# A change to a kernel

A Trainium2 kernel in raw Bass. Each change is traced through the code before it is run; then its result is given, and at the end why.

## The inputs

The reference program's inputs, by name, type and shape:

~~~text
x: float32 [8, 128, 128]
ctx_1024: float32 [8, 128, 128]
L0_attn_c_attn_w: float32 [384, 128]
L0_attn_c_attn_b: float32 [384]
L0_attn_q2l_w: float32 [32, 8]
L0_attn_q2l_b: float32 [32]
L0_attn_kv2l_w: float32 [32, 8]
L0_attn_kv2l_b: float32 [32]
L0_attn_l2o_w: float32 [8, 32]
L0_attn_l2o_b: float32 [8]
L0_attn_wqk_w: float32 [32, 32]
L0_attn_wqk_b: float32 [32]
L0_attn_cproj_w: float32 [128, 128]
L0_attn_cproj_b: float32 [128]
L0_xattn_wq_w: float32 [128, 128]
L0_xattn_wq_b: float32 [128]
L0_xattn_wk_w: float32 [128, 128]
L0_xattn_wk_b: float32 [128]
L0_xattn_wv_w: float32 [128, 128]
L0_xattn_wv_b: float32 [128]
L0_xattn_wo_w: float32 [128, 128]
L0_xattn_wo_b: float32 [128]
L0_ffn_Win: float32 [128, 64]
L0_ffn_bin_: float32 [64]
L0_ffn_W1: float32 [64, 16]
L0_ffn_b1: float32 [64, 16]
L0_ffn_W2: float32 [64, 16]
L0_ffn_b2: float32 [64]
L0_ffn_Wout: float32 [64, 128]
L0_ffn_bout: float32 [128]
L1_attn_pos_phases: float32 [2048, 128]
L1_attn_Wpv: float32 [128, 128]
L1_attn_bpv: float32 [128]
L1_attn_Wk: float32 [128, 128]
L1_attn_bk: float32 [128]
L1_attn_Wkv: float32 [128, 128]
L1_attn_bkv: float32 [128]
L1_attn_Wg1: float32 [256, 128]
L1_attn_bg1: float32 [128]
L1_attn_Wg2: float32 [128, 1]
L1_attn_bg2: float32 [1]
L1_attn_Wb1: float32 [128, 64]
L1_attn_bb1: float32 [64]
L1_attn_Wb2: float32 [64, 2]
L1_attn_bb2: float32 [2]
L1_attn_ln_g: float32 [128]
L1_attn_ln_b: float32 [128]
L1_attn_Wo: float32 [128, 128]
L1_attn_bo: float32 [128]
L1_xattn_wq: float32 [128, 128]
L1_xattn_bq: float32 [128]
L1_xattn_wk: float32 [128, 128]
L1_xattn_bk: float32 [128]
L1_xattn_wv: float32 [128, 128]
L1_xattn_bv: float32 [128]
L1_xattn_wo: float32 [128, 128]
L1_xattn_bo: float32 [128]
L1_ffn_W1: float32 [512, 128]
L1_ffn_b1: float32 [512]
L1_ffn_W2: float32 [128, 512]
L1_ffn_b2: float32 [128]
L2_attn_Wi: float32 [128, 128]
L2_attn_bi: float32 [128]
L2_attn_Wh: float32 [128, 128]
L2_attn_bh: float32 [128]
L2_xattn_WQ: float32 [128, 128]
L2_xattn_WK: float32 [128, 128]
L2_xattn_WV: float32 [128, 128]
L2_xattn_Wout: float32 [128, 128]
L2_xattn_p_param: float32 [128]
L2_xattn_shift: float32 [128]
L2_ffn_Wg: float32 [8, 128]
L2_ffn_W1: float32 [8, 512, 128]
L2_ffn_b1: float32 [8, 512]
L2_ffn_Wo: float32 [128, 256]
L2_ffn_bo: float32 [128]
L3_attn_Wq: float32 [128, 128]
L3_attn_Wk: float32 [128, 128]
L3_attn_Wv: float32 [128, 128]
L3_attn_Wo: float32 [128, 128]
L3_xattn_Wq: float32 [128, 128]
L3_xattn_bq: float32 [128]
L3_xattn_Wk: float32 [128, 128]
L3_xattn_bk: float32 [128]
L3_xattn_Wv: float32 [128, 128]
L3_xattn_bv: float32 [128]
L3_xattn_Wo: float32 [128, 128]
L3_xattn_bo: float32 [128]
L3_ffn_w_gate: float32 [512, 128]
L3_ffn_w_up: float32 [512, 128]
L3_ffn_w_down: float32 [128, 512]
~~~

## The kernel

This version passes the check below. Parts that the changes do not touch are left out, as marked.

~~~python
from contextlib import ExitStack
import numpy as np
import concourse.bass as bass
from concourse import mybir
ALU = mybir.AluOpType
ACT = mybir.ActivationFunctionType
AXIS_X = mybir.AxisListType.X
F32 = mybir.dt.float32
BF16 = mybir.dt.bfloat16
B, T, D = 8, 128, 128
H, HD = 16, 8
HH = H // 2
# ... lines 13 to 56 left out
    def step(self, name):
        assert self.names[self.n] == name, (self.names[self.n], name)
        self.n += 1
        return 1
    def after(self, name):
        return self.base + self.names.index(name) + 1
def build(nc, packs, x_dram, ctx_dram, out_dram):
    with ExitStack() as ctx:
# ... lines 65 to 106 left out
        mask16 = sb("mask16", [128, T], BF16)
# ... lines 108 to 116 left out
        psum = ctx.enter_context(nc.psum_tensor("psum", [128, 8, 512], F32))
        ident = W("C", "identity")
        pe_done, act_done, vec_done, pool_done = (sem(x) for x in ("pe_done", "act_done", "vec_done", "pool_done"))
        P, A, V, G = Steps(), Steps(), Steps(), Steps()
# ... lines 121 to 147 left out
        def bank(n, width=512, rows=128):
# ... lines 149 to 214 left out
        LN = dict(pe=["xT0", "xT1"], act=["root", "xnT0", "xnT1"], vec=["stats", "aggr", "rstd", "xn0", "xn1"])
        def ln_vector(vec, source, target, again=""):
# ... lines 217 to 248 left out
        def keep_busy(pe, n, count):
            for _ in range(count):
                pe.matmul(by_batch(n), ident16[:], over_batches(ident16[:], HB), start=True, stop=True)
        def ln_tensor(pe, busy=14):
            keep_busy(pe, 1, busy)
# ... lines 254 to 294 left out
        bias16 = flat(contextT[:]).bitcast(BF16)
        peaks, p_inv = small[:, 20], small[:, 21, 0:1]
        p_abs, p_sign, p_used, p_moved = (small[:, 16 + j, 0:1] for j in range(4))
        mean_v, mean_z = S(4), S(5)
        turns, red, absolute = (S(6)[:, j] for j in range(3))
        late_half = flat(S(9)[:, HB:B]).bitcast(BF16)
        normed_halves = normedT_padded[:].rearrange("p b t -> p (b t)")[:, 0:B * T].bitcast(BF16)
        stack_at = lambda j: flat_all(scratch[:, j:j + 4]).bitcast(BF16).rearrange("p (q b t) -> p q b t", q=HH, b=B)
        ahead_copies = [(m, slot) for m in range(PARTS) for slot in KEY_PARTS if KEY_PARTS[slot] == m]
        ahead = {
            "L0": dict(n=0, full=S(8), stack=stack_at(10), table=mean_values, parts=(
                ternary["L3"][:, 0:2].rearrange("p a f -> p (a f)"), ternary["L1"][:].rearrange("p a f -> p (a f)"), late_half)),
            "L1": dict(n=1, full=S(17), stack=stack_at(4), table=values, parts=(
                normed_halves[:, 0:B * T], normed_halves[:, B * T:2 * B * T], flat(S(16)[:, HB:B]).bitcast(BF16))),
            "L2": dict(n=2, full=S(19), stack=stack_at(4), table=mean_values, parts=(
                flat(S(16)).bitcast(BF16)[:, 0:B * T], flat(S(16)).bitcast(BF16)[:, B * T:2 * B * T],
                flat(S(18)[:, 0:HB]).bitcast(BF16))),
            "L3": dict(n=3, full=S(14), stack=stack_at(10), table=mean_values, parts=(
                flat(S(15)).bitcast(BF16)[:, 0:B * T], flat(S(15)).bitcast(BF16)[:, B * T:2 * B * T], late_half)),
        }
        def ahead_count(pack, m):
            return PARTS * ahead[pack]["n"] + m + 1
        def as_rows(part):
            return part.rearrange("p (b t) -> p b t", b=B)
        def high_ahead(engine, pack):
            home = ahead[pack]
            engine.tensor_copy(home["parts"][0], flat(home["full"])).then_inc(parts_ahead, 1)
        def rest_ahead(pool, pack):
            home = ahead[pack]
            pool.wait_ge(parts_ahead, ahead_count(pack, 0))
            pool.tensor_tensor(flat(home["full"]), flat(home["full"]), home["parts"][0], ALU.subtract).then_inc(
                pool_done, G.step("ahead_rest"))
        def low_ahead(pool, pack):
            home = ahead[pack]
            pool.wait_ge(parts_ahead, ahead_count(pack, 1))
            pool.tensor_tensor(home["parts"][2], flat(home["full"]), home["parts"][1], ALU.subtract).then_inc(parts_ahead, 1)
        def values_ahead(pool, pack, wait):
            table, vb = head_values(ahead[pack]["table"]), W(pack, "xv_b").rearrange("p (q t d) -> p q t d", t=2, d=HD)
            pool.wait_ge(act_done, A.after(wait))
            for b in range(B):
                last = pool.tensor_tensor(table[:, b], table[:, b], vb, ALU.add)
            last.then_inc(pool_done, G.step("ahead_values"))
        def constant_rows(queue, stack, constant):
            return queue.dma_start(stack[PEAK_SLOT::SLOTS].rearrange("r q b t -> r (q b t)"),
                                   constant[:].unsqueeze(1).broadcast_to([128, B, T]))
        def ones_ahead(queue, pack):
            constant_rows(queue, ahead[pack]["stack"], minus_ones).then_inc(keys_ahead, 16)
        def stack_ahead(queue, pack, copies):
            for m, slot in copies:
                queue.wait_ge(parts_ahead, ahead_count(pack, m))
                queue.dma_start(ahead[pack]["stack"][slot::SLOTS], as_rows(ahead[pack]["parts"][m])).then_inc(
                    keys_ahead, 16)
        def stacked_attention(pack, q, k, scale, q_b=None, k_b=None, wv=None, vb=None, ob=None, values=values,
                              self_attention=False, mask=None, keep=None, bias=None, prepare=False):
            made = [] if wv is None else ["v0", "v1"]
            source = normedT if self_attention else contextT
            n = stages_so_far["all"]
            done = B * n
            done_biased, done_masked = B * stages_so_far["biased"], B * stages_so_far["masked"]
            stages_so_far["all"] += 1
            stages_so_far["biased"] += bias is not None
            stages_so_far["masked"] += mask is not None
            ctx_all = normed
            early = not self_attention
            key_stack = own_stack if self_attention else ahead[pack]["stack"]
            grouped = mask is None and bias is None
            direct = 2
            def placed(b):
                return 16 * (len(range(direct + (direct + b) % 2, B, 2)) * n + (b - direct) // 2 + 1)
            done_grouped = B * stages_so_far["grouped"]
            done_turned = done - done_grouped
            stages_so_far["grouped"] += grouped
            sums, n_mats = small[:, 0], len(ternary_weights)
            c1, c2 = 6.28125, float(2 * np.pi - 6.28125)
            plan(pe=[*(["wsum", "mean"] if prepare else []), *LN["pe"], "q0", "q1"] if early else
                 [*LN["pe"], "q0", "q1", "k", *made, "ahead_k", "ahead_v0", "ahead_v1"],
                 act=([*LN["act"], "qhigh0",
                      *(["mean", "p_abs", "p_sign", "ln", "exp"] if prepare else [])] if early else
                      [*LN["act"], "qhigh0", "khigh"]),
                 vec=([*LN["vec"], *(["wclip", "wrec", "rows0", "rows1", "rows2", "rows3"] if prepare else []),
# ... lines 375 to 382 stand in the diff
                return act.copy(out, source) if bias is None else act.activation(out, source, ACT.Identity, bias=bias)
            def rest(vec, out, source, bias, high):
                return vec.scalar_tensor_tensor(out=out, in0=source, scalar=0.0 if bias is None else bias, in1=high,
                                                op0=ALU.add, op1=ALU.subtract)
            def sums_bank(b):
                return 6 + b % 2 if grouped else 6
            def peaks_bank(b):
                return 6 + b % 2 if grouped and b != 2 else 7
            def tile_of(stack, t, p, b):
                return stack[TILE * t:TILE * t + TILE, p, b]
            def stack_keys_of(queue, m, h, slots):
                if m == 0:
                    queue.wait_ge(act_done, A.after("khigh"))
                elif m == 1:
                    queue.wait_ge(vec_done, V.after("kmid"))
                else:
                    queue.wait_ge(pool_done, G.after("klow"))
                for slot in slots:
                    if KEY_PARTS[slot] == m:
                        queue.dma_start(key_stack[slot::SLOTS, :, HB * h:HB * h + HB], half(key_parts[:, m], h)).then_inc(
                            keys_stacked_second if h else keys_stacked, 16)
            def stack_queries_of(queue, m, h, slots):
                if m == 0 and h == 0:
                    queue.wait_ge(act_done, A.after("qhigh0"))
                else:
                    queue.wait_ge(vec_done, V.after(f"{('qhigh', 'qmid', 'qlow')[m]}{h}"))
                for slot in slots:
                    if QUERY_PARTS[slot] == m:
                        queue.dma_start(query_stack[slot::SLOTS, :, HB * h:HB * h + HB],
                                        half(query_parts[:, m], h)).then_inc(queries_stacked[h], 16)
            def stack_copies(queue, query_slots, key_slots):
                for h in range(2):
                    for m in range(PARTS):
                        stack_queries_of(queue, m, h, query_slots)
                        if not early:
                            stack_keys_of(queue, m, h, key_slots)
            with nc.Block() as block:
                @block.sync
                def _(sync):
                    sync.wait_ge(vec_done, V.after("aggr"))
                    constant_rows(sync, query_stack, zeros).then_inc(queries_stacked[0], 16)
                    if not early:
                        constant_rows(sync, key_stack, minus_ones).then_inc(keys_stacked, 16)
                    stack_copies(sync, (0, 1, 5, 4), (0, 2, 3))
                    if not early:
                        ones_ahead(sync, "L3")
                    for b in range(direct, B):
                        sync.wait_ge(peaks_copied, done + b + 1)
                        sync.dma_start(query_stack[PEAK_SLOT::SLOTS, :, b], peaksT[:, b % 2]).then_inc(
                            peaks_placed[b % 2], 16)
                        if not early:
                            at = TERMS * (b - direct) // (B - direct)
                            stack_ahead(sync, "L3", ahead_copies[at:TERMS * (b + 1 - direct) // (B - direct)])
                @block.tensor
                def _(pe):
                    def k_product():
                        for h in range(2):
                            last = pe.matmul(bank(4 + h), k, half(source, h), start=True, stop=True)
                        last.then_inc(pe_done, P.step("k"))
                    def v_product():
                        for h in range(len(made)):
                            for i in range(HB):
                                last = pe.matmul(by_batch(2 + h)[:, i], source[:, HB * h + i], wv, start=True, stop=True)
                            last.then_inc(pe_done, P.step(f"v{h}"))
                    def products_ahead():
                        for h in range(2):
                            last = pe.matmul(bank(h), W("L3", "xk"), half(contextT, h), start=True, stop=True)
                        last.then_inc(pe_done, P.step("ahead_k"))
                        for h in range(2):
                            pe.wait_ge(vec_done, V.after(f"v{h}"))
                            for i in range(HB):
                                last = pe.matmul(by_batch(2 + h)[:, i], contextT[:, HB * h + i], W("L3", "xv"), start=True,
                                                 stop=True)
                            last.then_inc(pe_done, P.step(f"ahead_v{h}"))
                    def scores(b, h):
                        if b == 0 and h == 0:
                            if early:
                                pe.wait_ge(keys_ahead, 16 * (TERMS + 1) * (ahead[pack]["n"] + 1))
                            else:
                                pe.wait_ge(keys_stacked, 16 * (TERMS + 1))
                        if b == HB and h == 0 and not early:
                            pe.wait_ge(keys_stacked_second, 16 * TERMS)
                        if b == 0 and h == 0:
                            if not early:
                                pe.wait_ge(vec_done, V.after("ahead_k"))
                            pe.wait_ge(act_done, A.after("xnT1"))
                            if mask is not None:
                                pe.wait_ge(vec_done, V.after("mask16"))
# ... lines 471 to 476 left out
                        elif h == 1 and not early:
                            pe.wait_ge(vec_done, V.after("ahead_v1"))
                        elif h == 1 and output["here"] is not None:
                            pe.wait_ge(vec_done, V.after("added1"))
                        for t in range(2):
                            if mask is not None:
                                pe.matmul(by_batch(2 * h + t), ident16[:], over_batches(mask16[:], HB), start=True, stop=False)
# ... lines 484 to 486 left out
                        alone = mask is None and bias is None
# ... lines 488 to 497 left out
                        if b >= 4:
                            pe.wait_ge(sums_taken if grouped else results_made, done + b - 3)
                        pe.matmul(psum[0:128, peaks_bank(b), 2 * T:3 * T], peak_parts[:], ident16[:], start=True,
                                  stop=True).then_inc(peaks_turned, 1)
                    def turned(b, h):
                        if h == 0 and b < direct:
                            pe.wait_ge(peaks_copied, done + b + 1)
                        elif h == 0:
                            pe.wait_ge(peaks_placed[b % 2], placed(b))
                        if b or h:
                            if bias is None:
                                pe.wait_ge(half_probs, 2 * (done + b) + h)
                            else:
                                pe.wait_ge(turned_biased, 2 * (done_biased + b) + h)
                        else:
                            pe.wait_ge(vec_done, V.after("clear"))
                            if prepare:
                                pe.wait_ge(act_done, A.after("mean"))
                        by_product = mask is not None and h == 1
                        if by_product:
                            for t in range(2):
                                pe.matmul(by_batch(4 + t), mask16[:], over_batches(ident16[:], HB), start=True, stop=False)
                        for i in range(HB):
                            for t in range(2):
                                last = pe.matmul(by_batch(4 + t)[:, i],
                                                 tile_of(key_stack, t, HB * h + i, b),
                                                 tile_of(query_stack, t, HB * h + i, b),
                                                 start=not by_product and (b >= direct or i == 0),
                                                 stop=b >= direct and (not by_product or i == HB - 1))
                        if b < direct:
                            for i in range(HB):
                                for t in range(2):
                                    tile, pair = slice(TILE * t, TILE * t + PARTS * HH), HB * h + i
                                    last = pe.matmul(by_batch(4 + t)[:, i],
                                                     peak_rows[tile, pair:pair + 1].broadcast_to([PARTS * HH, T]),
                                                     peaksT[tile, b % 2], start=False, stop=i == HB - 1)
                        last.then_inc(turned_made, 1)
                    def weigh(b, h):
                        if h == 0 and grouped:
                            if b >= 2:
                                pe.wait_ge(sums_taken, done + b - 1)
                            pe.wait_ge(peaks_copied, done + min(b + 3 if b else 2, B))
                        elif h == 0 and b:
                            pe.wait_ge(sums_taken, done + b)
                        if mask is None or h == 1:
                            pe.wait_ge(half_probs, 2 * (done + b) + h + 1)
                        else:
                            pe.wait_ge(first_half_kept, done_masked + b + 1)
                        for t in range(2):
                            for i in range(HB):
                                last = pe.matmul(psum[LAT * i:LAT * i + 2 * (HD + 1), sums_bank(b), h * T:(h + 1) * T],
                                                 values[:, b, 2 * i + h if grouped else HB * h + i, (HD + 1) * t:(HD + 1) * (t + 2)],
                                                 probsT[:, HH * h + HB * t + i], start=t == 0, stop=t == 1)
                        last.then_inc(half_summed, 1)
                    def turn_sums(b):
                        pe.wait_ge(sums_taken, done + b + 1)
                        pe.wait_ge(peaks_copied, done + min(b + 4, B))
                        if b:
                            pe.wait_ge(results_made, done + b)
                        for h in range(2):
                            last = pe.transpose(by_batch(7)[:, h], small_sums[:, h], ident)
                        last.then_inc(sums_turned, 1)
                    pe.wait_ge(loaded["L0_rest" if pack == "L0" else pack], 16)
                    out_tensor(pe)
                    if prepare:
                        pe.wait_ge(weights_summed, 1)
                        pe.matmul(bank(7, n_mats), ones[:, 0:128], sums[:, 0:n_mats], start=True, stop=True).then_inc(
                            pe_done, P.step("wsum"))
                        for h in range(2):
                            last = pe.matmul(bank(4 + h), W("L0", "mean_v"), half(contextT, h), start=True, stop=True)
                        last.then_inc(pe_done, P.step("mean"))
                    ln_tensor(pe)
                    for h in range(2):
                        pe.wait_ge(act_done, A.after(f"xnT{h}"))
                        if prepare and h == 1:
                            pe.wait_ge(vec_done, V.after("wclip"))
                        pe.matmul(bank(6 + h), q, half(normedT, h), start=True, stop=True).then_inc(
                            pe_done, P.step(f"q{h}"))
                    if not early:
                        k_product()
# ... lines 578 to 586 stand in the diff
                    turn_peaks(0)
                    turned(0, 0)
                    scores(2, 0)
                    turn_peaks(1)
                    turned(0, 1)
                    scores(2, 1)
                    weigh(0, 0)
                    scores(3, 0)
                    scores(3, 1)
                    for b in range(1, B):
                        turned(b, 0)
                        if b == 1:
                            turn_peaks(2)
                        if b + 3 < B:
                            scores(b + 3, 0)
                        weigh(b - 1, 1)
                        if b + 2 < B:
                            turn_peaks(b + 2)
                        turned(b, 1)
                        if b + 3 < B:
                            scores(b + 3, 1)
                        if not grouped:
                            turn_sums(b - 1)
                        weigh(b, 0)
                    weigh(B - 1, 1)
                    if not grouped:
                        turn_sums(B - 1)
                @block.scalar
                def _(act):
                    def take_peaks(b):
                        act.wait_ge(peaks_turned, done + b + 1)
                        if b >= direct + 2:
                            act.wait_ge(peaks_placed[b % 2], placed(b - 2))
                        elif b >= 2:
                            act.wait_ge(turned_made, 2 * (done + b) - 2)
                        act.copy(peaksT[0:128, b % 2], psum[0:128, peaks_bank(b), 2 * T:3 * T]).then_inc(
                            peaks_copied, 1)
                    def exponential(b, h):
                        if bias is None:
                            act.wait_ge(turned_made, 2 * (done + b) + h + 1)
                        else:
                            act.wait_ge(turned_biased, 2 * (done_biased + b) + h + 1)
                        if b:
                            act.wait_ge(half_summed, 2 * (done + b) + h - 1)
                        heads = slice(HH * h, HH * h + HH)
                        act.activation(flat(probsT[:, heads]),
                                       banks(4, 2) if bias is None else flat(biased_scores[:, heads]),
                                       ACT.Exp, scale=scale if bias is None else 1.0).then_inc(half_probs, 1)
                    def take_sums(b):
                        act.wait_ge(half_summed, 2 * (done + b) + 2)
                        if b:
                            act.wait_ge(sums_turned, done_turned + b)
                        act.copy(flat(small_sums), bank(6, 2 * T)).then_inc(sums_taken, 1)
                    act.wait_ge(loaded["L0_rest" if pack == "L0" else pack], 16)
                    ln_root(act)
                    if early:
                        act.wait_ge(keys_ahead, 16 * (TERMS + 1) * (ahead[pack]["n"] + 1))
                    ln_scalar(act)
                    act.wait_ge(pe_done, P.after("q0"))
                    part(act, half(query_parts[:, 0], 0), by_batch(6), q_b).then_inc(act_done, A.step("qhigh0"))
                    if not early:
                        act.wait_ge(pe_done, P.after("k"))
                        part(act, key_parts[:, 0], by_batch(4, 2), k_b).then_inc(act_done, A.step("khigh"))
                    stack_copies(act, (3, 2, 7), (4, 1, 5, 7))
                    if prepare:
                        act.wait_ge(pe_done, P.after("mean"))
                        act.activation(mean_v, by_batch(4, 2), ACT.Abs, bias=W("L0", "shift")).then_inc(
                            act_done, A.step("mean"))
                        act.activation(p_abs, W("L0", "p"), ACT.Abs).then_inc(act_done, A.step("p_abs"))
                        act.wait_ge(vec_done, V.after("moved"))
                        act.activation(p_sign, p_moved, ACT.Sign).then_inc(act_done, A.step("p_sign"))
                    act.preload_act_table(ACT.Exp)
                    take_peaks(0)
                    for b in range(B):
                        exponential(b, 0)
                        if b < 2:
                            take_peaks(b + 1)
                        if b and b + 2 < B:
                            take_peaks(b + 2)
                        if b and not grouped:
# ... lines 667 to 678 left out
                def _(pool):
                    if not early:
                        pool.wait_ge(vec_done, V.after("krest"))
                        pool.wait_ge(vec_done, V.after("kmid"))
# ... lines 683 to 687 left out
                    if not early:
                        pool.wait_ge(vec_done, V.after("ahead_k"))
# ... lines 690 to 713 left out
                def _(vec):
                    def key_parts_steps():
                        vec.wait_ge(act_done, A.after("khigh"))
                        rest(vec, key_rest, by_batch(4, 2), k_b, key_parts[:, 0]).then_inc(vec_done, V.step("krest"))
                        vec.wait_ge(vec_done, V.after("krest"))
                        vec.tensor_copy(key_parts[:, 1], key_rest).then_inc(vec_done, V.step("kmid"))
                    def query_parts_steps(h):
                        high, mid, low = (half(query_parts[:, m], h) for m in range(PARTS))
                        left = half(query_rest, h)
                        if h:
                            vec.wait_ge(pe_done, P.after("q1"))
                            if q_b is None:
                                ins = vec.tensor_copy(high, by_batch(6 + h))
                            else:
                                ins = vec.tensor_scalar(high, by_batch(6 + h), q_b, None, ALU.add)
                            ins.then_inc(vec_done, V.step("qhigh1"))
                            vec.wait_ge(vec_done, V.after("qhigh1"))
                        else:
                            vec.wait_ge(act_done, A.after("qhigh0"))
                        rest(vec, left, by_batch(6 + h), q_b, high).then_inc(vec_done, V.step(f"qrest{h}"))
                        vec.wait_ge(vec_done, V.after(f"qrest{h}"))
                        vec.tensor_copy(mid, left).then_inc(vec_done, V.step(f"qmid{h}"))
                        vec.wait_ge(vec_done, V.after(f"qmid{h}"))
                        vec.tensor_tensor(low, left, mid, ALU.subtract).then_inc(vec_done, V.step(f"qlow{h}"))
# ... lines 738 to 747 left out
                    def take_values():
                        for h in range(len(made)):
# ... lines 750 to 753 left out
                    def take_ahead():
                        vec.wait_ge(pe_done, P.after("ahead_k"))
                        vec.tensor_scalar(ahead["L3"]["full"], by_batch(0, 2), W("L3", "xk_b"), None, ALU.add).then_inc(
                            vec_done, V.step("ahead_k"))
# ... lines 758 to 788 left out
                        recs = row_rec[:].rearrange("p (h k t) -> p h k t", h=2, t=2)
                        scaled = scaled_sums.rearrange("p (k h t d) -> p h k t d", h=2, t=2, d=HD)
                        vec.wait_ge(half_summed, 2 * (done + b) + 2)
                        vec.transpose(flat(small_sums), bank(sums_bank(b), 2 * T)).then_inc(sums_taken, 1)
                        vec.wait_ge(sums_taken, done + b + 1)
                        vec.reciprocal(recs, sums[:, :, :, HD:2 * HD + 2:HD + 1]).then_inc(sums_inverted, 1)
                        vec.wait_ge(sums_inverted, done + b + 1)
                        for h in range(2):
                            last = vec.tensor_tensor(
                                scaled[:, h], sums[:, h, :, 0:2 * HD + 2].rearrange("p k (t c) -> p k t c", t=2)[:, :, :, 0:HD],
                                recs[:, h].unsqueeze(3).broadcast_to([128, HB, 2, HD]), ALU.mult)
                        last.then_inc(sums_scaled, 1)
                        vec.wait_ge(sums_scaled, done_grouped + b + 1)
                        vec.transpose(ctx_all[:, b], scaled_sums).then_inc(results_made, 1)
                    def normalise(b):
                        sums = bank(7, 2 * T).rearrange("p (q c) -> p q c", c=LAT)
                        recs = row_rec[:].rearrange("p (q t) -> p q t", t=2)
                        vec.wait_ge(sums_turned, done_turned + b + 1)
                        if b:
                            vec.wait_ge(results_made, done + b)
                        vec.reciprocal(recs, sums[:, :, HD:2 * HD + 2:HD + 1]).then_inc(sums_inverted, 1)
                        vec.wait_ge(sums_inverted, done + b + 1)
                        vec.tensor_tensor(
                            ctx_all[:, b].rearrange("p (q t d) -> p q t d", t=2, d=HD),
                            sums[:, :, 0:2 * HD + 2].rearrange("p q (t c) -> p q t c", t=2)[:, :, :, 0:HD],
                            recs.unsqueeze(3).broadcast_to([128, HH, 2, HD]), ALU.mult).then_inc(results_made, 1)
                    def chain(ins, name):
                        ins.then_inc(vec_done, V.step(name))
                        vec.wait_ge(vec_done, V.after(name))
                    def sum_weights():
                        for p in ("L1", "L3"):
                            vec.wait_ge(loaded[p], 16)
                        for m, (p, name) in enumerate(ternary_weights):
                            last = vec.tensor_reduce(sums[:, m:m + 1], W(p, name), AXIS_X, ALU.add,
                                                     apply_absolute_value=True)
                        last.then_inc(weights_summed, 1)
                    def scale_weights():
                        vec.wait_ge(pe_done, P.after("wsum"))
                        chain(vec.tensor_scalar(weight_scales[:, 0:n_mats], bank(7, n_mats), 1.0 / (FF * D), 1e-5,
                                                ALU.mult, ALU.max), "wclip")
                        vec.reciprocal(weight_inverses[:, 0:n_mats], weight_scales[:, 0:n_mats]).then_inc(
                            vec_done, V.step("wrec"))
                    def weights_and_phases():
                        ts, stt = vec.tensor_scalar, vec.scalar_tensor_tensor
                        ts(p_moved, W("L0", "p"), 0.0005, None, ALU.add).then_inc(vec_done, V.step("moved"))
                        chain(ts(turns, W("L1", "phases"), float(1 / (2 * np.pi)), ROUND, ALU.mult, ALU.add), "p0")
                        chain(ts(turns, turns, ROUND, None, ALU.subtract), "p1")
                        chain(stt(out=red, in0=turns, scalar=-c1, in1=W("L1", "phases"), op0=ALU.mult, op1=ALU.add), "p2")
                        chain(stt(out=red, in0=turns, scalar=-c2, in1=red, op0=ALU.mult, op1=ALU.add), "p3")
                        ts(red, red, PI_BELOW, -PI_BELOW, ALU.min, ALU.max).then_inc(vec_done, V.step("p4"))
                    def means(b):
                        ts, tt = vec.tensor_scalar, vec.tensor_tensor
                        if b == 0:
                            vec.wait_ge(act_done, A.after("p_sign"))
                            chain(ts(p_abs, p_abs, 0.001, 100.0, ALU.max, ALU.min), "pclip")
                            chain(tt(p_used, p_abs, p_sign, ALU.mult), "p")
                            vec.reciprocal(p_inv, p_used).then_inc(vec_done, V.step("pinv"))
                        if b == 1:
                            ts(mean_v, mean_v, 1e-10, None, ALU.max).then_inc(vec_done, V.step("vclip"))
                        if b == 3:
                            vec.wait_ge(act_done, A.after("ln"))
                            chain(ts(mean_z, mean_z, p_used, None, ALU.mult), "z")
                        if b == 4:
                            vec.tensor_reduce(peaks, mean_z, AXIS_X, ALU.max).then_inc(vec_done, V.step("peak"))
                        if b in (5, 6):
                            h = b - 5
                            vec.wait_ge(vec_done, V.after("peak"))
                            tt(half(mean_z, h), half(mean_z, h),
                               half(peaks, h).unsqueeze(2).broadcast_to([128, HB, T]),
                               ALU.subtract).then_inc(vec_done, V.step(f"less{h}"))
                    if prepare:
                        sum_weights()
                    ln_vector(vec, residual, normed)
                    if prepare:
                        scale_weights()
                        peak_rows_steps()
                    if bias is not None:
                        vec.wait_ge(loaded[pack], 16)
                        vec.tensor_scalar(bias16, bias, 1.0 / scale, None, ALU.mult).then_inc(
                            vec_done, V.step("bias16"))
# ... lines 869 to 879 stand in the diff
                    for b in range(2):
                        largest(b, 0)
                        largest(b, 1)
                    for b in range(B):
                        more = b + 3 < B
                        if bias is not None:
                            bias_turned(b, 0)
                        if b == 0:
                            largest(2, 0)
                        if b and more:
                            largest(b + 3, 0)
                        if mask is not None:
                            keep_allowed(b)
                        if bias is not None:
                            bias_turned(b, 1)
                        if b == 0:
                            largest(2, 1)
                            largest(3, 0)
                            largest(3, 1)
                        elif more:
                            largest(b + 3, 1)
                        if b:
                            (normalise_grouped if grouped else normalise)(b - 1)
                        if prepare:
                            means(b)
                    (normalise_grouped if grouped else normalise)(B - 1)
        value_bias = small[:, 22, 0:1]
        def latent_stage(scale, causal):
            q_mapped, k_rot = scratch[:, 0:4], scratch[:, 4:8]
            qkT = scratch[:, 8:10]
            context, joined_parts, joined = probsT[:, 0:B], probsT[:, B:B + GROUPS], probsT[:, B + GROUPS]
            joined_bias = small[:, 0, 0:GROUPS]
            ctx_all = normed
            sides = [("q", 0), ("k", 0), ("k", 1), ("q", 1)]
            units = [(x, h, s, j) for x, h in sides for s in ("lat", "swap") for j in range(2)]
            unit_banks = [(0, 2, 4)[u % 3] for u in range(12)] + [6, 2, 4, 6]
            weight_of = {"qlat": "q_lat", "qswap": "q_swap", "klat": "kv_lat", "kswap": "k_swap"}
            bias_of = {"qlat": "q_lat_b", "qswap": "q_swap_b", "klat": "kv_lat_b", "kswap": "k_swap_b"}
            aheads = ["ahead_k0", "ahead_k1", "ahead_v0", "ahead_v1"]
            home = ahead["L0"]
            def turned_part(x, s, j):
                return S((10 if x == "q" else 16) + 2 * j + (s == "swap"))
            def pair_of(table, j, h):
                return table[:, 2 * j:2 * j + 2, HB * h:HB * h + HB]
            def unit_name(u):
                x, h, s, j = units[u]
                return f"{x}{h}{s}{j}"
            plan(pe=[*LN["pe"], "qx0", "kx0", "u0", "u1", "qx1", "kx1", *[f"u{u}" for u in range(2, 7)], "map0", "map1",
                     "u7", "u8", "u9", "map2", "map3", *[f"u{u}" for u in range(10, 16)], "parts", "ctxT0", "ctxT1",
                     "joined", "v", *[f"map{g}" for g in range(4, 8)], *aheads],
                 act=[*LN["act"], "qx0", "kx0", "qx1", "kx1", *[f"map{g}" for g in range(4)], "parts", "ctx0", "ctx1",
                      "joined", "v", *[f"map{g}" for g in range(4, 8)], *aheads],
                 vec=[*LN["vec"], *[unit_name(u) for u in range(16)]],
                 pool=["q00", "q01", "k00", "k01", "k10", "k11", "q10", "q11", "bias", "ahead_rest", "ahead_values"])
            with nc.Block() as block:
                @block.sync
                def _(sync):
                    sync.dma_start(residual[:], x_dram.rearrange("b t d -> t b d")).then_inc(loaded["x"], 16)
                    sync.dma_start(weights["C"][:], packs["C"]).then_inc(loaded["C"], 16)
                    first = where["L0", "l2o"][0]
                    sync.dma_start(weights["L0"][:, 0:first], packs["L0"][:, 0:first]).then_inc(loaded["L0"], 16)
                    sync.dma_start(context, ctx_dram.rearrange("b t d -> t b d")).then_inc(loaded["ctx"], 16)
                    sync.dma_start(weights["L0"][:, first:], packs["L0"][:, first:]).then_inc(loaded["L0_rest"], 16)
                    for p in ("L1", "L2", "L3"):
                        sync.dma_start(weights[p][:], packs[p]).then_inc(loaded[p], 16)
                    stack_ahead(sync, "L0", ahead_copies)
                    ones_ahead(sync, "L0")
                @block.gpsimd
                def _(pool):
                    def add(x, h, j):
                        pool.wait_ge(vec_done, V.after(f"{x}{h}swap{j}"))
                        lat, swap = turned_part(x, "lat", j), turned_part(x, "swap", j)
                        if x == "q":
                            pool.tensor_tensor(lat, lat, swap, ALU.add).then_inc(pool_done, G.step(f"{x}{h}{j}"))
                        else:
                            pool.tensor_tensor(pair_of(k_rot, j, h), lat.rearrange("p (g b) t -> p g b t", g=2),
                                               swap.rearrange("p (g b) t -> p g b t", g=2), ALU.add).then_inc(
                                pool_done, G.step(f"{x}{h}{j}"))
                    def mask_keys(b):
                        for g in range(GROUPS):
# ... lines 960 to 994 left out
                    values_ahead(pool, "L0", "ahead_v1")
# ... lines 996 to 1307 left out
        def hinge_ffn():
# ... lines 1309 to 1311 left out
            plan(pe=[*LN["pe"], "s", "meanT", "o0", "o1"],
                 act=[*LN["act"], "s", *[f"h{i}" for i in range(steps)], "mean_values", "sin_p", "abs_p", "cos_p"],
                 vec=[*LN["vec"], *[f"g{i}" for i in range(steps)], "r0", "r1"], pool=["bias"])
# ... lines 1315 to 1387 left out
        def phase_memory():
# ... lines 1389 to 1397 left out
            plan(pe=[*LN["pe"], "pv", "keys", "hidden", "kv", "branch", "gate", "l0", "l1", "ahead_k", "ahead_v", "turn", "lnT", "out"],
                 act=[*LN["act"], "pv", "keys", "hidden", "branch", "kv", "abs_k", "sin_k", "cos_k", "gates", "l1",
                      "ahead_k", "ahead_v", "log", "root", "w_pos", "w_kv", "tokens", "root2", "ln"],
                 vec=[*LN["vec"], "const", "carry", "cv", "cm", "sv", "k0", "angle", "sm", "pc", "ps", "p", *ternary_steps("L1"),
                      "g", "gmax", "vg", "wc", "wm", "diff", "ws", "wn", "ks", "k", "bp", "bk", "b",
                      *[x + "2" for x in LN["vec"]], "r0", "r1"],
                 pool=["bias", "input", "ahead_rest", "kc", "wr", "ahead_values"])
            with nc.Block() as block:
                @block.tensor
                def _(pe):
# ... lines 1408 to 1428 left out
                    product(6, w("xk"), contextT).then_inc(pe_done, P.step("ahead_k"))
                    pe.wait_ge(act_done, A.after("ahead_k"))
# ... lines 1431 to 1446 left out
                def _(act):
# ... lines 1448 to 1473 left out
                    act.wait_ge(pe_done, P.after("ahead_k"))
                    act.activation(home["parts"][0], banks(6, 2), ACT.Identity, bias=w("xk_b")).then_inc(parts_ahead, 1)
                    act.activation(flat(home["full"]), banks(6, 2), ACT.Identity, bias=w("xk_b")).then_inc(
                        act_done, A.step("ahead_k"))
# ... lines 1478 to 1498 left out
                def _(pool):
# ... lines 1500 to 1504 left out
                    pool.wait_ge(act_done, A.after("ahead_k"))
# ... lines 1506 to 1581 left out
        def quantised_ffn(pack, gated):
# ... lines 1583 to 1607 left out
            plan(pe=["xqT0", "xqT1",
# ... lines 1609 to 1611 left out
                 vec=[*LN["vec"], "amax", "aclip", "inv", "sx", "x0", "xq0", "x1", "xq1", "scales", "scales2", *vec_names,
# ... lines 1613 to 1615 left out
            with nc.Block() as block:
# ... lines 1617 to 1694 left out
                def _(pe):
                    out_tensor(pe)
                    keep_busy(pe, 1, 24)
# ... lines 1698 to 1797 left out
        def recurrence():
# ... lines 1799 to 1802 left out
            plan(pe=["ahead_k", *LN["pe"], "inputs", "hT"], act=["root", "ahead_k", "xnT0", "xnT1"],
                 vec=[*LN["vec"], *ternary_steps("L3"), "r"], pool=["ahead_rest"])
            with nc.Block() as block:
# ... lines 1806 to 1813 left out
                def _(pe):
# ... lines 1815 to 1817 left out
                    last.then_inc(pe_done, P.step("ahead_k"))
# ... lines 1819 to 1832 left out
                    def step(t):
                        pe.wait_ge(state_made, t)
                        for j in range(4):
                            last = pe.matmul(banks(2, 2)[32 * j:32 * j + 32, t * B:(t + 1) * B],
                                             W("L2", "wh", 32 * j, 32), states[:, t - 1], start=False, stop=True,
                                             skip_group_check=True)
                        last.then_inc(sum_made, 1)
# ... lines 1840 to 1849 left out
                def _(pool):
                    pool.wait_ge(act_done, A.after("ahead_k"))
# ... lines 1852 to 1861 left out
                def _(act):
                    ln_root(act)
                    act.wait_ge(pe_done, P.after("ahead_k"))
                    act.copy(flat(home["full"]), banks(4, 2)).then_inc(act_done, A.step("ahead_k"))
# ... lines 1866 to 1868 left out
                    def step(t):
                        if t:
                            act.wait_ge(sum_made, t)
                        act.activation(states[:, t], banks(2, 2)[:, t * B:(t + 1) * B],
                                       ACT.Tanh).then_inc(state_made, 1)
# ... lines 1874 to 1879 left out
        def experts_ffn():
# ... lines 1881 to 1903 left out
            plan(pe=[*LN["pe"], "gate", "h0", "h1", "h2", "wT", "h3", "c0",
# ... lines 1905 to 1907 left out
                 act=[*LN["act"], "exp", "s0", "s1", "s2", "wT", *[f"s{u}" for u in range(3, len(order))]],
                 vec=[*LN["vec"], *gates, *weighted,
# ... lines 1910 to 2066 left out
        stage(lambda: (
            stacked_attention("L3", W("L3", "sq"), W("L3", "sk"), HD ** -0.5, wv=W("L3", "sv"), self_attention=True,
                              mask=W("L3", "sparse"), keep=W("L3", "keep")),
# ... lines 2070 to 2205 left out
~~~

## The check

Each version is built for the chip and then run in the instruction-level simulator with its race detector on. The run must end, and the outputs must be finite and agree with the reference within bounds. A version can fail by a data race, a semaphore race, a deadlock, NaN or inf, wrong values, a read of memory that it has not written, or a refusal by the build. The simulator fills memory that was never written with NaN and refuses most reads of bytes that still belong to an earlier tile.

## Change 1, to the kernel above

~~~diff
--- before.py
+++ after.py
@@ -375,8 +375,8 @@
                       *(["bias16"] if bias is not None else []), "qrest0", "qmid0", "qlow0", "qhigh1", "qrest1", "qmid1", "qlow1", "clear",
                       *(["moved", "p0", "p1", "p2", "p3", "p4", "pclip", "p", "pinv", "vclip",
                          "z", "peak", "less0", "less1"] if prepare else [])] if early else
-                      [*LN["vec"], "qrest0", "qmid0", "qlow0", "krest", "kmid", "qhigh1", "qrest1", "qmid1", "qlow1",
-                       "mask16", *made, "ahead_k", "ahead_v0", "ahead_v1", "clear"]),
+                      [*LN["vec"], "qrest0", "qmid0", "qlow0", "krest", "kmid", *made, "ahead_k", "ahead_v0", "ahead_v1",
+                       "mask16", "qhigh1", "qrest1", "qmid1", "qlow1", "clear"]),
                  pool=[*([] if early else ["klow"]), *(["bias"] if ob is not None else []),
                        *([] if early else ["ahead_rest"])])
             def part(act, out, source, bias):
@@ -578,9 +578,9 @@
                         v_product()
                         pe.wait_ge(act_done, A.after("xnT1"))
                         products_ahead()
-                        keep_busy(pe, 7, 20)
+                        keep_busy(pe, 7, 6)
                     else:
-                        keep_busy(pe, 1, 32)
+                        keep_busy(pe, 1, 20)
                     for b in range(2):
                         scores(b, 0)
                         scores(b, 1)
@@ -869,11 +869,11 @@
                     query_parts_steps(0)
                     if not early:
                         key_parts_steps()
-                    query_parts_steps(1)
                     if not early:
-                        vec.tensor_copy(mask16[:], mask).then_inc(vec_done, V.step("mask16"))
                         take_values()
                         take_ahead()
+                        vec.tensor_copy(mask16[:], mask).then_inc(vec_done, V.step("mask16"))
+                    query_parts_steps(1)
                     vec.memset(bank(6, 2 * T), 0.0).then_inc(vec_done, V.step("clear"))
                     if prepare:
                         weights_and_phases()
~~~

### Trace

1. Hunks in order.
   - Plan list for the non-early case: `*made, "ahead_k", "ahead_v0", "ahead_v1", "mask16"` move in front of `"qhigh1", "qrest1", "qmid1", "qlow1"`. This alters the `vec_done` numbers only.
   - Tensor block: `keep_busy(pe, 7, 20)` becomes 6 (PSUM bank 7), and `keep_busy(pe, 1, 32)` becomes 20 (bank 1).
   - Vector block: in the non-early stage, `take_values()`, `take_ahead()` and the `mask16` copy run before `query_parts_steps(1)`. The early stages keep their order.

2. Do the step names still match the assert in `Steps.step`? The new Vector order is qrest0, qmid0, qlow0, krest, kmid, v0, v1, ahead_k, the ahead_v pair, mask16, qhigh1, qrest1, qmid1, qlow1, clear. The plan gives that same sequence with `made = ["v0", "v1"]`. The middle of `take_ahead` is left out, but its first step is printed as `V.step("ahead_k")`. No mismatch shows.

3. Can the new order close a wait cycle? Vector now waits early for the v products and for `P.after("ahead_k")`. The Tensor queue issues q0, q1, k, v0, v1, then `products_ahead`, whose printed waits are `vec.after("v0")` and `after("v1")`. Neither depends on qhigh1. The queue copies of h=1 wait for `V.after("qhigh1")` and later steps, and nothing before ahead_v1 in the printed Tensor code needs those copies. `scores(0,0)` needs mask16 and `keys_stacked`, and both stay reachable. No cycle appears.

4. Who owns bank 7 in the L3 stage? Its q product is `pe.matmul(bank(6 + h), q, half(normedT, h), start=True, stop=True)`, so h=0 fills bank 6 and h=1 fills bank 7. The readers of bank 7 are in `query_parts_steps(1)`: `vec.tensor_copy(high, by_batch(6 + h))` or its biased form, then `rest(vec, left, by_batch(6 + h), q_b, high)`. The bank must hold q1 until qrest1 completes.

5. Who writes bank 7 next? After `products_ahead()` comes `keep_busy(pe, 7, 6)`. Each trip is `pe.matmul(by_batch(n), ident16[:], over_batches(ident16[:], HB), start=True, stop=True)` with n=7. With start=True the matmul overwrites the data it addresses, and these are identity products. `keep_busy` contains no wait.

6. What ordered those two before the change? The last Vector wait ahead of `keep_busy` is `pe.wait_ge(vec_done, V.after("v1"))`, inside `products_ahead` at h=1. With five LN steps, the old numbering was qrest0 6, qmid0 7, qlow0 8, krest 9, kmid 10, qhigh1 11, qrest1 12, qmid1 13, qlow1 14, mask16 15, v0 16, v1 17. Passing v1 implied that qrest1 had completed, so bank 7 was free.

7. And after it? Now v0 is 11, v1 is 12, ahead_k 13, ahead_v0 14, ahead_v1 15, mask16 16, qhigh1 17, qrest1 18. The wait for v1 covers 12 steps and none of the bank 7 reads. Does another wait close it? On the Tensor side, `last.then_inc(pe_done, P.step("ahead_v1"))` is followed directly by the six filler matmuls. On the Vector side, the q1 read waits only for `P.after("q1")`, long since met. Vector reaches it only after draining the ahead banks and copying the mask, while Tensor fills bank 7 straight after issuing the ahead_v1 products. No edge runs from qrest1 to the fillers, or from the fillers to qhigh1.

8. The fillers and the Vector reads are therefore unordered on one bank and on all its quadrants. The Trainium skill's PSUM page says engines must be kept apart by bank × quadrant with semaphores, and that TensorE and VectorE meeting there is a collision. On the likely timing the reads would also return identity data instead of q1, a finite wrong value. Reducing the count from 20 to 6 leaves the missing edge missing.

9. Remaining places. In early stages `keep_busy(pe, 1, 20)` uses the same bank as before, with fewer trips. `scores` still waits for `V.after("mask16")`, now 16, and for ahead_k and ahead_v1, all in prefix order. The clear of bank 6 stays after qrest0 and before `turned(0,0)`, which waits for it. Whether the earlier write of `ahead["L3"]["full"]` overlaps `query_rest` or `key_rest` depends on left-out lines.

10. Weighing: the bank 7 conflict exists on every schedule, since no wait links the two sides, and the race detector should meet it before the outputs are compared. Wrong values rank second. Forecast: a data race between the filler matmuls on bank 7 and Vector's qhigh1/qrest1 reads in L3.

Verdict before the run: it fails with a data race (chance of passing: 3 in 100).

### Result

The version failed with a data race.

~~~text
PsumBankConflict: PSUM bank conflict (core 0): DVE READ(psum) and the earlier PE WRITE(psum) both use PSUM bank 7, partitions 0-31, and nothing orders them: the earlier instruction is PE instruction #2777 and engine DVE is only synchronized with PE instructions through #2771.
Prior Instruction I-6839 :  PE Matmult out=[dt.float32@psum_set+3584:[[4096, 128], [1, 512]]] in=[dt.bfloat16@ident16_set:[[128, 128], [0, 4], [1, 128]], dt.bfloat16@ident16_set:[[128, 128], [1, 128]]] start_tensor_calc=True stop_tensor_calc=True tile_size=(128, 128) tile_position=(0, 0) 
Current Instruction I-7716 : DVE TensorCopy wait:S[pe_done]>=173 out=[dt.bfloat16@scratch_set+33280:[[40960, 128], [1, 512]]] in=[dt.float32@psum_set+3584:[[4096, 128], [1, 512]]]  update:S[vec_done]++1
~~~

## Trying a fix

Steps 4 to 7 found this: PE Matmult I-6839 (PE #2777, `psum_set+3584`, bank 7) is a `keep_busy(pe, 7, 6)` filler, and DVE TensorCopy I-7716 is qhigh1's read. DVE knows PE only through #2771. The fillers need a bank whose reads the v1 wait covers.

~~~diff
--- before.py
+++ after.py
@@ -579,5 +579,5 @@
                         pe.wait_ge(act_done, A.after("xnT1"))
                         products_ahead()
-                        keep_busy(pe, 7, 6)
+                        keep_busy(pe, 5, 6)
                     else:
                         keep_busy(pe, 1, 20)
~~~

Bank 5 holds only the k product. Vector's krest follows Scalar's khigh and precedes v1, for which Tensor waits before the fillers; `turned(0, 0)` then restarts the bank in queue order. Bank 7 keeps q1 until its reads. No count or space changes. The main risk is hidden: Pool's ahead work may now start before `query_parts_steps(1)` ends, and left-out placements decide whether `late_half` or S(14) overlaps `query_rest`. A pass is more likely than not. Chance of passing: 72 in 100.

The patched version passed the check.

The pass confirms that the v1 wait covers bank 5 and that no overlap feared between Pool's ahead work and `query_rest` fails the check; that fear rested on left-out lines, as the forecast said. The patch cures the fault: the six fillers stay, no wait is added and the reordering is kept whole. The cut from 32 to 20 fillers in early stages passed only with the rest, and the patched version was not run on a chip.

## Why change 1 failed

The deciding rule is in the message and in the Trainium skill's page on PSUM: order two engines by bank and quadrant. Before the change, the Tensor engine's wait for v1, at 17, implied qrest1, at 12, and so protected q1 in bank 7 without naming it. A chip would be harmed: identity products can replace q1 before it is read, and overlapping accesses raise `PSUM_COLLISION` (not run).

The trace in hindsight. The trace's forecast was right. Steps 6 and 7 decided it, by recounting what `V.after("v1")` implies, and both counts hold, taking the five entries of `LN["vec"]`.

Step 8's "On the likely timing" is a guess about values; the run stopped at the conflict, so it shows no wrong values. They would come from the same fault, which the patched version does not have.

The pass of the patched version settles, for the check, the doubts about a wait cycle in step 3 and about `ahead["L3"]["full"]` overlapping `query_rest` or `key_rest` in step 9, which rested on left-out lines. It also fits step 2, where part of `take_ahead` was unseen.

To carry over. When steps on one engine are reordered and other engines wait on its count, list for each such wait the reads and writes that it used to cover and recount them, above all for filler matmuls that overwrite a PSUM bank and carry no wait of their own.
